# A change to a kernel

A Trainium2 kernel in raw Bass. Each change is traced through the code before it is run; then its result is given, and at the end why.

## The inputs

From the reference program:

~~~python
kernel_name = 'mk_prb_d1_jaxref_r8_e04012'
_drawn_inputs = setup_inputs
def setup_inputs(seed: int=0):
    np.random.seed(seed)
    _w = jnp.asarray
    def _L0_attn_setup():
        import jax, jax.numpy as jnp
        import numpy as np
        import math
        B, T, C = (4, 256, 128)
        N_HEAD = 16
        HEAD_DIM = C // N_HEAD
        key = jax.random.key(seed)
        k1, k2, k3, k4, k5 = jax.random.split(key, 5)
        s = 1.0 / math.sqrt(C)
        return {'x': jax.random.normal(k1, (B, T, C), dtype=jnp.float32), 'W_attn': jax.random.normal(k2, (3 * C, C), dtype=jnp.float32) * s, 'b_attn': jax.random.normal(k3, (3 * C,), dtype=jnp.float32) * 0.02, 'W_proj': jax.random.normal(k4, (C, C), dtype=jnp.float32) * s, 'b_proj': jax.random.normal(k5, (C,), dtype=jnp.float32) * 0.02}
    _L0_attn_in = _L0_attn_setup()
    def _L0_ffn_setup():
        import jax, jax.numpy as jnp
        import numpy as np
        N_EXPERT_CAPACITY = 2
        key = jax.random.key(seed)
        k1, k2, k3, k4 = jax.random.split(key, 4)
        B, S, D, E, F = (8, 128, 128, 8, 256)
        x = jax.random.normal(k1, (B, S, D), dtype=jnp.float32)
        choice_w = jax.random.uniform(k2, (E, D), dtype=jnp.float32, minval=-1.0, maxval=1.0) * (1.0 / np.sqrt(D))
        w1 = jax.random.uniform(k3, (E, D, F), dtype=jnp.float32, minval=-1.0, maxval=1.0) * (1.0 / np.sqrt(D))
        w2 = jax.random.uniform(k4, (E, F, D), dtype=jnp.float32, minval=-1.0, maxval=1.0) * (1.0 / np.sqrt(F))
        return {'x': x, 'choice_w': choice_w, 'w1': w1, 'w2': w2}
    _L0_ffn_in = _L0_ffn_setup()
    _d = {'L0_attn_x': _L0_attn_in['x'], 'L0_attn_W_attn': _L0_attn_in['W_attn'], 'L0_attn_b_attn': _L0_attn_in['b_attn'], 'L0_attn_W_proj': _L0_attn_in['W_proj'], 'L0_attn_b_proj': _L0_attn_in['b_proj'], 'L0_ffn_choice_w': _L0_ffn_in['choice_w'], 'L0_ffn_w1': _L0_ffn_in['w1'], 'L0_ffn_w2': _L0_ffn_in['w2']}
    _x0 = _d['L0_attn_x']
    _d['L0_attn_x'] = jax.random.normal(jax.random.fold_in(jax.random.key(seed), 1), (1, 2048, 128), dtype=_x0.dtype)
    del _x0
    return _d
def setup_inputs(seed=0):
    import zlib
    import numpy as np
    out = dict(_drawn_inputs(seed))
    spreads = {}
    factors = {'L0_attn_b_proj': 3.02}
    for name, (base, spread) in spreads.items():
        noise = np.random.default_rng([zlib.crc32(name.encode()), seed]).standard_normal(out[name].shape)
        drawn = base * np.exp(spread * noise) if base else spread * noise
        out[name] = jnp.asarray(drawn.astype(out[name].dtype))
    for name, factor in factors.items():
        out[name] = (out[name] * factor).astype(out[name].dtype)
    return out
~~~

## The kernel

This version passes the check below. Parts that the changes do not touch are left out, as marked.

~~~python
from contextlib import ExitStack
import concourse.bass as bass
from concourse import mybir
F32 = mybir.dt.float32
BF16 = mybir.dt.bfloat16
I32 = mybir.dt.int32
U32 = mybir.dt.uint32
F16 = mybir.dt.float16
ALU = mybir.AluOpType
ACT = mybir.ActivationFunctionType
AX = mybir.AxisListType
def block_kernel(nc, x, w_attn, b_attn, w_proj, b_proj, choice_w, w1, w2, out):
    T, C = x.shape[1], x.shape[2]
    P = 128
    NT = T // P
    H = 16
    D = C // H
    E, F = choice_w.shape[0], w1.shape[2]
    FH = F // P
    TOPK = T * 2 // E
    N = 512
    NC = T // N
    PIECES = [(0, N), (N, 2 * N), (2 * N, T)]
    NP = len(PIECES)
    TPC = N // P
    HG = 4
    G = H // HG
    SCALE = 1.0 / float(D) ** 0.5
    EPS = 1e-5
    BITS = 30
    INF = 3.0e38
    BOUND_LIMIT = 35.0 / SCALE / 1.02
    K_PART = [0, 0, 0, 1, 1, 2]
    Q_PART = [2, 0, 1, 0, 1, 0]
# ... lines 35 to 38 left out
    STEPS = []
    for _c in range(NC):
        _d = TPC * _c
# ... lines 42 to 45 left out
    NS = len(STEPS)
# ... lines 47 to 50 left out
    UNITS = [(k, p) for k in range(NS) for p in ([(0, 1)] if k in HALF_STEP else [(0,), (1,)])]
    NU = len(UNITS)
# ... lines 53 to 56 left out
    SB = 3
    PB = 4
# ... lines 59 to 62 left out
    RADIX = 2
    NV = (1 << RADIX) - 1
    ROUNDS = BITS // RADIX
    CROWDED = [k for k in range(NS) if k in CHUNK_END or len(STEPS[k + 1][2]) == 2]
    def next_free(at, apart=1):
        at += apart
        while at % NS in CROWDED:
# ... lines 70 to 72 left out
    while len(SEARCH_AT) <= ROUNDS:
# ... lines 74 to 82 left out
    LIST_AT = next_free(PACK_AT[-1], PACK_LAG)
    def clear_of_half(at):
        while at % NS in HALF_STEP or (at + 1) % NS in HALF_STEP:
            at += 1
        return at
    EXPERT_AT = LIST_AT + 5
    TURNS = {}
# ... lines 90 to 105 stand in the diff
    DP = 4
    PRE = NT // 2
    SEL_0 = PRE + 1
    PK_P, PK_N, PK_GATE, PK_W = 0, 1, 2, 5
    PIECE_N = NT // 4
    LAST_OF_CHUNK = [LAST_UNIT[CHUNK_END[c]] for c in range(NC)]
    LAST_OF_KEYS = [max(LAST_UNIT[k] for k in range(NS) for b in STEPS[k][1] if b[0] // TPC == c)
                    for c in range(NC)]
    ctx = ExitStack()
    with ctx:
        def sb(name, shape, dt=F32):
            return ctx.enter_context(nc.sbuf_tensor(name, shape, dt))
        def sem(name):
            return ctx.enter_context(nc.semaphore(name))
        x_sb = sb("x_sb", [P, NT, C])
        xn = sb("xn", [P, NT, C])
        xnT = sb("xnT", [P, T])
# ... lines 123 to 125 left out
        centre = sb("centre", [P, TPC])
        ident = sb("ident", [P, P])
        w_last = sb("w_last", [P, C])
        last_rec = sb("last_rec", [P, 2, 2 * HG])
        last_wide = sb("last_wide", [P, 2, 2 * HG, 32])
        w_rows = sb("w_rows", [P, 4, C])
        cw_rows = sb("cw_rows", [E, C])
        wT = sb("wT", [P, 4, C])
# ... lines 134 to 137 left out
        qT = sb("qT", [P, T])
        kT = sb("kT", [P, T])
        zeros = sb("zeros", [H, N], BF16)
        parts = sb("parts", [P, 2, 3, T], BF16)
        v_all = sb("v_all", [P, NT, C])
        v_grp = sb("v_grp", [P, 2, NT, HG, 32])
        k_aug = sb("k_aug", [HALF + KR, 2, T], BF16)
        q_aug = sb("q_aug", [HALF + KR, 2, T], BF16)
# ... lines 146 to 148 left out
        key_row = sb("key_row", [1, 2, PRE + NT, H])
        most_sq = sb("most_sq", [1, NT, H])
# ... lines 151 to 153 left out
        row_max = sb("row_max", [P, HG * NT])
        half_max = sb("half_max", [P, 2])
        row_shift = sb("row_shift", [P, NSH, HG * NT], BF16)
        NB = P // H
        head_sel = sb("head_sel", [P, 2 * P - H], BF16)
        bound = sb("bound", [P, 2, P])
        shift = sb("shift", [P, 2, P], BF16)
        m_space = sb("m_space", [P, T])
        causal = sb("causal", [P, P])
        probs = sb("probs", [P, PB, HG, N])
# ... lines 164 to 170 stand in the diff
        thr = sb("thr", [P, E])
        cand = sb("cand", [P, 2, 1 + NV, E])
        passed = sb("passed", [P, NV, E])
        above = sb("above", [P, NV, NT, E], BF16)
# ... lines 175 to 179 left out
        w2_x = sb("w2_x", [P, XB, FH, C])
# ... lines 181 to 205 left out
        X_AT = 2 * T
        assert NT * E * PK_W * (1 + SLOT_TILES) <= X_AT
# ... lines 208 to 211 left out
        y_exp = m_space[:, T // 2:T].rearrange("p (b t c) -> p b t c", b=2, t=SLOT_TILES)
        bank = [ctx.enter_context(nc.psum_tensor(f"bank{i}", [P, 2, N], F32)) for i in range(4)]
        scores = bank[:SB]
        acc = bank[3][:, 0]
        spare = bank[3][:, 1]
# ... lines 217 to 222 stand in the diff
        shift_rows = shift_dram.rearrange("g p a i t -> (g p a) i t")
        y_flat = y_dram.rearrange("g h r t -> (g h) r t")
        s_x = [sem(f"x_loaded{c}") for c in range(NC)]
        s_w = sem("weights_loaded")
# ... lines 227 to 276 left out
        s_exp = sem("probs_ready")
# ... lines 278 to 283 left out
        s_above = sem("candidates_compared")
        s_count = sem("tokens_above_counted")
        s_search = sem("threshold_step")
        s_route = sem("routing_tables_step")
# ... lines 288 to 299 left out
        s_xgT = sem("gathered_T_ready")
        s_hread = sem("hidden_copied")
        s_yexp = sem("expert_rows_ready")
        s_yfree = sem("expert_rows_buffer_free")
# ... lines 304 to 311 stand in the diff
        s_lden = sem("last_denominators_turned")
        s_lrec = sem("last_denominators_inverted")
        s_linv = sem("last_inverses_widened")
        s_lspread = sem("last_inverses_spread")
# ... lines 316 to 322 stand in the diff
        s_ha = sem("hidden_ready")
        s_mo = sem("expert_product")
        s_out = sem("output_tile_ready")
        s_done = sem("output_stored")
        last_project, last_den, last_spread = [scores[(NU * G - 3 + i) % SB] for i in range(SB)]
# ... lines 328 to 336 left out
        FIRST_SHIFTS = 2 + HG
        block = ctx.enter_context(nc.Block())
        def chunk(c):
            return slice(c * N, (c + 1) * N)
# ... lines 341 to 350 left out
        def first_shifts(queue, p):
            for a in reversed(range(2)):
                h = 2 * p + a
                queue.dma_start(q_aug[HALF * a + ROWS:HALF * a + ROWS + 1, p, chunk(0)],
                                shift[h:h + H * (TPC - 1) + 1:H, 0, :]).then_inc(s_stage_q[0], 16)
# ... lines 356 to 364 left out
        def _(sp):
# ... lines 366 to 376 left out
            with nc.allow_non_contiguous_dma("a bias per partition"):
                sp.dma_start(b_qk[:, :], b_attn[0:2 * C].rearrange("(i p) -> p i", p=P)).then_inc(s_bias, 16)
            sp.dma_start(b_v[:, :], b_attn[2 * C:3 * C].partition_broadcast(P)).then_inc(s_bias, 16)
            sp.dma_start(b_o[:, :], b_proj.partition_broadcast(P)).then_inc(s_bias, 16)
            sp.wait_ge(s_const, 2)
            sp.dma_start(shift_rows[:, 1:NSH, :].rearrange("h i (c t) -> h (i c) t", t=N),
                         zeros[:, :].unsqueeze(1).broadcast_to([H, (NSH - 1) * NC, N])).then_inc(s_shiftzero, 16)
# ... lines 384 to 390 left out
            def store_part(i, side, part):
                rows = [r for r, p in enumerate((K_PART, Q_PART)[side]) if p == part]
# ... lines 393 to 426 left out
            with sp.If(loose > 0):
# ... lines 428 to 434 left out
                with sp.Fori(0, G) as g:
                    sp.wait_ge(s_gsent, 16 * NSH * HG * g + 1)
                    for a in range(2):
                        if a == 1:
                            sp.wait_ge(s_gread, HG * NT * g + (2 * NT + 1))
                        for side, rows in enumerate((k_aug, q_aug)):
                            sp.dma_start(rows[PRODUCTS[0], :, :], product_dram[side, bass.ds(g, 1), :, a, :, :]
                                         .rearrange("g p r t -> r (g p) t")).then_inc(s_gstage, 16)
                    sp.wait_ge(s_gshift, g + 1)
                    with nc.allow_non_contiguous_dma("a query's shift from its partition into a row"):
                        for h in reversed(range(HG)):
                            for i in reversed(range(NSH)):
                                dst = shift_dram[bass.ds(g, 1), h // 2, h % 2, i, :]
                                sp.dma_start(dst.rearrange("g (n p) -> p (g n)", p=P),
                                             row_shift[:, i, h * NT:(h + 1) * NT]).then_inc(s_gsent, 16)
                sp.wait_ge(s_gsent, 16 * NSH * HG * G + 1)
                for c in range(2):
                    stage_q(sp, 0, chunk(c), s_restage)
                    stage_k(sp, 0, chunk(c), s_restage)
            sp.wait_ge(s_dram[2], 16 * N_PIECE_DMAS)
            for c in range(2, NC):
                stage_q(sp, 0, chunk(c), s_stage_q[c])
                stage_k(sp, 0, chunk(c), s_stage_k[c])
            for c in range(NC):
                sp.wait_ge(s_xn[c], 1)
            sp.dma_start(xn_dram.rearrange("(n p) c -> p n c", p=P), xn[:, :, :]).then_inc(s_xnsent, 16)
            sp.dma_start(total_dram.rearrange("(n p) c -> p n c", p=P), x_sb[:, :, :]).then_inc(s_basesent, 16)
            sp.wait_ge(s_wt, 1)
            sp.wait_ge(s_wlast_zero, 1)
# ... lines 464 to 469 stand in the diff
                    sp.dma_start(y_dram[bass.ds(g, 1), :, :, c * N:(c + 1) * N].rearrange("g h r t -> (g h r) t"),
                                 y_acc[:, c % 2, :]).then_inc(s_ysent[c % 2], 16)
                def load_y(c):
                    sp.wait_ge(s_ysent[c % 2], 16 * ((NC // 2) * g + c // 2 + 1) + 1)
                    cs = slice(c * N, (c + 1) * N)
                    sp.dma_start(y_den[:, c, :], y_flat[:, D, cs].rearrange("h (b t) -> h b t", b=DP))\
                      .then_inc(s_den[c], 16)
                    sp.dma_start(y_num[:, cs], y_flat[:, 0:D, cs]).then_inc(s_yload[c], 16)
                for c in range(NC - 1):
                    if not last:
                        sp.wait_ge(s_sready, NU * g + LAST_OF_CHUNK[c] + 1)
                        stage_q(sp, g + 1, chunk(c), s_stage_q[c])
# ... lines 482 to 484 left out
                    if last and c == 1:
                        cs = chunk(NC - 1)
                        sp.dma_start(y_den[0:OTHERS * DP, NC - 1, :],
# ... lines 488 to 493 stand in the diff
                        stage_k(sp, g + 1, chunk(c), s_stage_k[c])
                    sp.wait_ge(s_sready, NU * g + NU)
                    stage_q(sp, g + 1, chunk(NC - 1), s_stage_q[NC - 1])
                    send_y(NC - 1)
            for g in range(G):
                group(g, g == G - 1)
            sp.wait_ge(s_added, 16 * SLOT_TILES * E)
            total_t = total_dram.rearrange("(n p) c -> p n c", p=P)
            for c in range(NC):
                ns = slice(TPC * c, TPC * (c + 1))
                sp.dma_start(total[:, ns, :], total_t[:, ns, :]).then_inc(s_total[c], 16)
            o_t = out[0].rearrange("(n p) c -> p n c", p=P)
            outputs = [slice(TPC * c, TPC * (c + 1)) for c in range(NC - 1)]
            outputs += [slice(NT - TPC, NT - TPC // 2), slice(NT - TPC // 2, NT)]
            for i, ns in enumerate(outputs):
                sp.wait_ge(s_out, i + 1)
# ... lines 510 to 512 left out
        def _(pool):
# ... lines 514 to 519 left out
            pool.affine_select(out=ident[:, :], in_=ident[:, :], compare_op=ALU.not_equal, fill=1.0, base=0,
                               pattern=[[-1, P]], channel_multiplier=1).then_inc(s_ident, 1)
# ... lines 522 to 524 left out
            step(pool.memset(head_sel[:, :], 1.0))
            step(pool.affine_select(out=head_sel[:, :], in_=head_sel[:, :], compare_op=ALU.is_ge, fill=0.0,
                                    base=D * (P - H), pattern=[[-D, 2 * P - H]], channel_multiplier=1))
            pool.affine_select(out=head_sel[:, :], in_=head_sel[:, :], compare_op=ALU.is_ge, fill=0.0,
# ... lines 529 to 534 stand in the diff
            for c in range(NC):
                pool.wait_ge(s_xn[c], 1)
            step(pool.memset(future[:, :], 0.0))
            pool.affine_select(out=future[:, :], in_=future[:, :], compare_op=ALU.is_ge, fill=-INF, base=0,
                               pattern=[[-1, P]], channel_multiplier=1).then_inc(s_const, 1)
            step(pool.memset(tri[:, :], 1.0))
            pool.affine_select(out=tri[:, :], in_=tri[:, :], compare_op=ALU.is_gt, fill=0.0, base=0,
                               pattern=[[1, P]], channel_multiplier=-1).then_inc(s_const, 1)
            pool.iota(lane_int, [[1, P]], base=0, channel_multiplier=0)
            pool.iota(place[:, :, 0], [[0, NT]], base=0, channel_multiplier=1)
            step(pool.iota(place[:, :, 1], [[1, NT]], base=0, channel_multiplier=0))
            step(pool.tensor_copy(lane[:, :], lane_int))
            pool.memset(sel[:, :, :, :], 0.0)
            pool.memset(sel_sum[:, :, :, :, :], 0.0).then_inc(s_const, 1)
            pool.wait_ge(s_shiftzero, 16)
            pool.wait_ge(s_shiftsent[0], 16)
            stage_shifts(pool, 0, chunk(1), s_shifts_1)
# ... lines 552 to 557 stand in the diff
                pool.tensor_copy(payload[:, :, :, w], place[:, :, w].unsqueeze(2).broadcast_to([P, NT, E]))
            for i in range(3):
                pool.tensor_copy(payload[:, :, :, PK_GATE + i], half_gate[:, :, :]).then_inc(s_route, 1)
                pool.wait_ge(s_route, 2 + 2 * i)
                if i < 2:
                    pool.tensor_tensor(half_gate[:, :, :], half_gate[:, :, :], payload[:, :, :, PK_GATE + i],
                                       ALU.subtract)\
                        .then_inc(s_route, 1)
# ... lines 566 to 582 stand in the diff
                    pool.indirect_dma_start(x_got[:, i, t, :], None, xn_dram,
                                            bass.IndirectOffsetOnAxis(ap=token[:, e, t:t + 1], axis=0))\
                        .then_inc(s_got[i], 16)
            def fetch_weights(e):
# ... lines 587 to 589 left out
            pool.sem_inc(s_yfree, 2)
# ... lines 591 to 593 left out
            pool.dma_start(total_dram.rearrange("(n p) c -> p n c", p=P),
                           b_o[:, :].unsqueeze(1).broadcast_to([P, NT, C]), accum_op=ALU.add).then_inc(s_base, 16)
# ... lines 596 to 602 left out
            for e in range(E):
                pool.wait_ge(s_yexp, e + 2)
                if e >= 1:
                    pool.wait_ge(s_added, 16 * SLOT_TILES * e)
                    pool.sem_inc(s_yfree, 1)
                for t in range(SLOT_TILES):
                    pool.indirect_dma_start(total_dram, bass.IndirectOffsetOnAxis(ap=token[:, e, t:t + 1], axis=0),
                                            y_exp[:, e % 2, t, :], None, compute_op=ALU.add).then_inc(s_added, 16)
# ... lines 611 to 614 left out
        def _(act):
# ... lines 616 to 619 left out
            def copy_xnT(c):
                act.wait_ge(s_xt_ps, c + 1)
                act.activation(xnT[:, c * N:(c + 1) * N], flat(3 * (c % 2) + 2), ACT.Copy).then_inc(s_xt, 1)
            def square(c, side):
                act.wait_ge(s_cast[side][c], 1)
                act.activation(sq[:, side, chunk(c)], parts[:, side, 0, chunk(c)], ACT.Square).then_inc(s_sq, 1)
# ... lines 626 to 634 left out
            act.activation(wT[:, :, :], flat(0).rearrange("p (i c) -> p i c", i=4), ACT.Copy).then_inc(s_wt, 1)
# ... lines 636 to 682 left out
            act.sem_inc(s_exp, SB)
            act.sem_inc(s_pfree, PB)
# ... lines 685 to 690 left out
            def exponentials(g, u):
                k, pairs = UNITS[u]
                buf = scores[(NU * g + u) % SB]
                own = probs[:, (NS * g + k) % PB]
                act.wait_ge(s_sready, NU * g + u + 1)
                if u == FIRST_UNIT[k]:
                    act.wait_ge(s_pfree, NS * g + k + 1)
                if k in HALF_STEP:
                    src = buf[:, :, :].rearrange("q a (p n) -> q a p n", p=2)
                    dst = own[:, :, 0:N // 2].rearrange("q (p a) n -> q a p n", a=2)
                else:
                    src, dst = buf[:, :, :], own[:, 2 * pairs[0]:2 * pairs[0] + 2, :]
                act.activation(dst, src, ACT.Exp, scale=SCALE).then_inc(s_exp, 1)
# ... lines 704 to 710 left out
        def _(dve):
# ... lines 712 to 732 left out
            def value_rows(c):
                dve.wait_ge(s_v_ps, c + 1)
                dve.tensor_tensor(v_all[:, TPC * c:TPC * (c + 1), :],
                                  flat(VALUES_BANK[c]).rearrange("p (n c) -> p n c", n=TPC),
                                  b_v[:, :].unsqueeze(1).broadcast_to([P, TPC, C]), ALU.add).then_inc(s_v, 1)
            def remainder(c, side):
                dve.wait_ge(s_cast[side][c], 1)
                dve.scalar_tensor_tensor(out=(kT, qT)[side][:, chunk(c)], in0=flat(3 * (c % 2) + 1 - side),
                                         scalar=b_qk[:, 1 - side:2 - side], in1=parts[:, side, 0, chunk(c)],
                                         op0=ALU.add, op1=ALU.subtract).then_inc(s_rem[side][c], 1)
# ... lines 743 to 746 left out
            def third_part(side, a, b):
                for c in range(a // N, b // N):
                    dve.wait_ge(s_cast[side][c], 2)
                dve.tensor_tensor(parts[:, side, 2, a:b], (kT, qT)[side][:, a:b], parts[:, side, 1, a:b],
                                  ALU.subtract).then_inc(s_cast[side][b // N - 1], 1)
            def group_values(g):
# ... lines 753 to 756 left out
                src = v_all[:, :, HG * D * g:HG * D * (g + 1)].rearrange("p n (h d) -> p n h d", h=HG)
                dve.tensor_copy(v_grp[:, g % 2, :, :, 0:D], src).then_inc(s_vgrp, 1)
# ... lines 759 to 769 left out
            dve.scalar_tensor_tensor(out=centre[:, :], in0=mv[:, ns, 0], scalar=-1.0, in1=rstd[:, ns],
                                     op0=ALU.mult, op1=ALU.mult).then_inc(s_centre, 1)
# ... lines 772 to 796 left out
            rows = flat(0)[0:1, :].rearrange("o (s n h) -> o s n h", s=2, h=H)
# ... lines 798 to 812 left out
            dve.tensor_scalar(shift[:, :, :], bound[:, :, :], -1.02, None, ALU.mult).then_inc(s_shift, 1)
# ... lines 814 to 827 left out
            with dve.If(loose > 0):
                dve.sem_inc(s_gread, 1)
                dve.sem_inc(s_gsent, 1)
                with dve.Fori(0, G) as g:
                    with dve.Fori(0, 2) as a, dve.Fori(0, HG // 2) as p:
                        for n in range(NT):
                            dve.wait_ge(s_gscore, HG * NT * g + 2 * NT * a + NT * p + n + 1)
                            own = flat(n // TPC)[:, (n % TPC) * P:(n % TPC + 1) * P]
                            dve.tensor_tensor(own, own, future[:, :], ALU.add).then_inc(s_gstep, 1)
                            dve.wait_ge(s_gstep, 2 * HG * NT * g + 4 * NT * a + 2 * NT * p + 2 * n + 1)
# ... lines 838 to 843 left out
                            dve.wait_ge(s_gstep, 2 * HG * NT * g + 4 * NT * a + 2 * NT * p + 2 * n + 2)
                            dve.reduce_max(row_max[:, bass.ds(2 * NT * p + NT * a + n, 1)], half_max[:, 0:len(halves)], AX.X)\
                               .then_inc(s_gread, 1)
                    dve.wait_ge(s_gread, HG * NT * (g + 1) + 1)
                    dve.wait_ge(s_gsent, 16 * NSH * HG * g + 1)
                    dve.tensor_scalar(row_max[:, :], row_max[:, :], -1.0, None, ALU.mult).then_inc(s_gpart, 1)
# ... lines 850 to 859 left out
            dve.sem_inc(s_accfree, 1)
            dve.sem_inc(s_yexp, 1)
            for b in range(2):
                dve.sem_inc(s_ysent[b], 1)
# ... lines 864 to 881 left out
            def search_round(k):
                if k == 0:
                    search_step(dve.memset(cand[:, 0, 0, :], 0.0))
                if k in range(1, ROUNDS + 1):
# ... lines 886 to 892 left out
                    dst = new[:, 0, :] if k < ROUNDS else thr[:, :]
                    search_step(dve.reduce_max(dst, old.rearrange("p v e -> p e v"), AX.X))
                if k in range(ROUNDS):
                    own = cand[:, k % 2]
# ... lines 897 to 900 left out
                    dve.tensor_tensor(above[:, :, :, :],
                                      r_p[:, :, :].unsqueeze(1).broadcast_to([P, NV, NT, E]),
                                      own[:, 1:, :].unsqueeze(2).broadcast_to([P, NV, NT, E]), ALU.is_ge)\
                       .then_inc(s_above, 1)
            def select():
# ... lines 906 to 908 left out
                src, w, i = sel, 1, 0
                with nc.allow_low_precision(reason="counts up to the number of tiles"):
                    while w < NT:
                        dst = sel_sum[:, i % 2, :, :, :]
                        last = dve.tensor_tensor(dst[:, PRE:, :, :], src[:, PRE:PRE + NT + 1, :, :],
                                                 src[:, PRE - w:PRE + NT + 1 - w, :, :], ALU.add)
                        src, w, i = dst, 2 * w, i + 1
# ... lines 916 to 968 left out
            def expert(at):
                for _, e in turns_of("x", at):
                    dve.wait_ge(s_xgT_ps, e + 1)
                    dve.tensor_copy(xgT[:, :], spare).then_inc(s_xgT, 1)
                for f, e in turns_of("h", at):
                    dve.wait_ge(s_h, FH * e + f + 1)
                    dve.tensor_copy(hx[:, f, :], spare).then_inc(s_hread, 1)
                for f, e in turns_of("a", at):
                    dve.wait_ge(s_th, FH * e + f + 1)
                    dve.scalar_tensor_tensor(out=hT[:, f, :], in0=th[:, f, :], scalar=1.0, in1=hx[:, f, :],
                                             op0=ALU.add, op1=ALU.mult).then_inc(s_ha, 1)
                for half, e in turns_of("y", at):
                    if half == 1:
                        dve.wait_ge(s_mo, e + 1)
                        dve.wait_ge(s_yfree, e + 1)
                        own = gate[:, e, :]
                        dve.tensor_tensor(y_exp[:, e % 2, :, :], spare.rearrange("p (t c) -> p t c", t=SLOT_TILES),
                                          own.unsqueeze(2).broadcast_to([P, SLOT_TILES, C]), ALU.mult)\
                           .then_inc(s_yexp, 1)
            def mask(g, k):
# ... lines 989 to 991 left out
                own = probs[:, (NS * g + k) % PB].rearrange("q h (b n) -> q h b n", n=P)
                own = own[:, :, 0:TPC:TPC - 1, :] if len(places) == 2 else own[:, :, 0:1, :]
                for u in range(FIRST_UNIT[k], LAST_UNIT[k] + 1):
                    pairs = UNITS[u][1]
                    tile = own[:, 2 * pairs[0]:2 * pairs[-1] + 2]
                    dve.wait_ge(s_exp, NU * g + SB + u + 1)
                    dve.tensor_tensor(tile, tile, causal[:, :].unsqueeze(1).unsqueeze(1).broadcast_to(
                        [P, 2 * len(pairs), len(places), P]), ALU.min).then_inc(s_mask, 1)
            def invert(c):
# ... lines 1001 to 1018 stand in the diff
                link(dve.reciprocal(g_red[:, :], g_red[:, :]))
                dve.tensor_tensor(r_p[:, :, :], r_p[:, :, :], g_red[:, :].unsqueeze(2).broadcast_to([P, NT, E]),
                                  ALU.mult).then_inc(s_rp, 1)
            def group(g):
                mask(g, 0)
                if g == 0:
# ... lines 1025 to 1032 stand in the diff
                        dve.tensor_copy(y_acc[:, c % 2, :], acc).then_inc(s_accfree, 1)
                    if k + 1 < NS:
                        mask(g, k + 1)
                    search(NS * g + k)
                    route(NS * g + k)
                    expert(NS * g + k)
                    if k == VALUES_STEP and g + 1 < G:
# ... lines 1040 to 1049 stand in the diff
            for i in range(2):
                cs = slice(N // 2 * i, N // 2 * (i + 1))
# ... lines 1052 to 1058 stand in the diff
                cs = slice(N // 2 * i, N // 2 * (i + 1))
                dve.wait_ge(s_lspread, i + 1)
                dve.tensor_tensor(last_y[:, cs], last_y[:, cs], last_spread[:, i, 0:N // 2], ALU.mult)\
                   .then_inc(s_lnorm, 1)
            dve.wait_ge(s_total[NC - 1], 16)
            for i in range(2):
                dve.wait_ge(s_att, NC + i)
                dst = total[:, NT - TPC + 2 * i:NT - TPC + 2 * i + 2, :]
                dve.tensor_tensor(dst, dst, last_project[:, i, 0:2 * C].rearrange("p (n c) -> p n c", n=2), ALU.add)\
                   .then_inc(s_out, 1)
        @block.tensor
        def _(pe):
# ... lines 1071 to 1074 left out
            for i in range(4):
                pe.transpose(flat(0)[:, i * C:(i + 1) * C], w_rows[:, i, :], ident[:, :])
            pe.transpose(flat(1)[:, 0:E], cw_rows[:, :], ident[0:E, 0:E]).then_inc(s_wt_ps, 1)
            def transpose_xn(c):
# ... lines 1079 to 1081 left out
                for t in range(TPC):
                    last = pe.transpose(flat(3 * (c % 2) + 2)[:, t * P:(t + 1) * P], xn[:, TPC * c + t, :], ident[:, :])
# ... lines 1084 to 1156 left out
            with pe.If(loose > 0):
                with pe.Fori(0, G) as g:
                    with pe.Fori(0, 2) as a:
                        with pe.Fori(0, HG // 2) as p:
                            for b in range(NC):
                                with pe.Fori(0, TPC) as t:
                                    if b == 0:
                                        pe.wait_ge(s_gstage, 16 * 4 * g + 16 * 2 * a + 16 * 2)
                                    pe.wait_ge(s_gread, HG * NT * g + 2 * NT * a + NT * p + t + (TPC * b + 1))
# ... lines 1166 to 1172 left out
            def score(g, u):
# ... lines 1174 to 1183 left out
                pe.wait_ge(s_exp, NU * g + u + 1)
# ... lines 1185 to 1193 left out
            def values(g, k):
# ... lines 1195 to 1201 left out
                else:
                    pe.wait_ge(s_exp, NU * g + SB + LAST_UNIT[k] + 1)
# ... lines 1204 to 1209 left out
            def search(at):
                if at in SEARCH_AT[1:]:
                    k = SEARCH_AT.index(at)
                    pe.wait_ge(s_above, k)
                    pe.matmul(spare[:, 0:NV * NT * E], ones_pp[:, :], above[:, :, :, :].rearrange("p v n e -> p (v n e)"),
                              start=True, stop=True).then_inc(s_count, 1)
            def route(k):
                if k == RANK_AT:
                    pe.wait_ge(s_sel, 1)
                    own = sel[:, SEL_0:, :, :].rearrange("p n s e -> p (n s e)")
# ... lines 1220 to 1233 left out
            def expert(at):
                for _, e in turns_of("x", at):
                    if e == 0:
                        pe.wait_ge(s_token, 1)
                    pe.wait_ge(s_yexp, e + 1)
                    pe.wait_ge(s_got[e % XB], 16 * (SLOT_TILES + 2) * (e // XB + 1))
                    for t in range(SLOT_TILES):
                        last = pe.transpose(spare[:, t * P:(t + 1) * P], x_got[:, e % XB, t, :], ident[:, :])
                    last.then_inc(s_xgT_ps, 1)
                for f, e in turns_of("h", at):
# ... lines 1244 to 1247 left out
                    pe.matmul(spare, w1_x[:, e % XB, f * P:(f + 1) * P], xgT[:, :], start=True, stop=True)\
                      .then_inc(s_h, 1)
                for half, e in turns_of("y", at):
                    if half == 0:
                        pe.wait_ge(s_ha, FH * (e + 1))
                    for t in range(SLOT_TILES // 2 * half, SLOT_TILES // 2 * (half + 1)):
                        for f in range(FH):
                            last = pe.matmul(spare[:, t * C:(t + 1) * C], hT[:, f, t * P:(t + 1) * P],
                                             w2_x[:, e % XB, f, :], start=(f == 0), stop=(f == FH - 1))
                    if half == 1:
                        last.then_inc(s_mo, 1)
            def scores_ahead(g, k):
                for u in range(FIRST_UNIT[k] + LEAD, LAST_UNIT[k] + LEAD + 1):
                    if u < NU:
# ... lines 1262 to 1291 stand in the diff
                    pe.matmul(last_project[:, t // 2, (t % 2) * C:(t % 2 + 1) * C],
                              y_num[0:OTHERS * D, n * P:(n + 1) * P], wT[0:OTHERS * D, 3, :],
                              start=(t % 2 == 0), stop=False, skip_group_check=True)
            def group(g):
                for k in range(NS):
                    scores_ahead(g, k)
# ... lines 1298 to 1309 stand in the diff
            for g in range(G):
                group(g)
            last_y = y_acc[:, (NC - 1) % 2, :]
            pe.wait_ge(s_exp, SB + NU * G)
            for i in range(2):
# ... lines 1315 to 1321 stand in the diff
                pe.wait_ge(s_linv, i + 1)
                for t in range(2):
                    last = pe.matmul(last_spread[:, i, t * P:(t + 1) * P],
                                     last_wide[:, i, HG * t:HG * (t + 1), :].rearrange("p h m -> p (h m)"),
                                     ident[:, :], start=True, stop=True)
                last.then_inc(s_lspread, 1)
            pe.wait_ge(s_wlast, 16 * HG)
            for i in range(2):
                pe.wait_ge(s_lnorm, i + 1)
                for t in range(2):
                    n = 2 * i + t
                    last = pe.matmul(last_project[:, i, t * C:(t + 1) * C], last_y[:, n * P:(n + 1) * P], w_last[:, :],
# ... lines 1334 to 1353 left out
~~~

## The check

Each version is built for the chip and then run in the instruction-level simulator with its race detector on. The run must end, and the outputs must be finite and agree with the reference within bounds. A version can fail by a data race, a semaphore race, a deadlock, NaN or inf, wrong values, a read of memory that it has not written, or a refusal by the build. The simulator fills memory that was never written with NaN and refuses most reads of bytes that still belong to an earlier tile. The race detector takes semaphore waits and drains, with what follows from them, as order. Queue order serves between TensorE's matmuls and transposes, except in the row-tile case below; on another engine it does not order a compute instruction's write after an earlier compute instruction's read, whatever the distance. It also counts as data races, when nothing orders them, two engines on one PSUM bank and 32-partition quadrant, reads included; two matmuls from different row tiles of one tiling mode into one bank and quadrant; and two Pool instructions in which different Q7 cores both read or both write the same 16 partitions, the cores being counted from each operand's start partition. A wait on an engine's compute instruction covers its earlier compute instructions. Most reads of SBUF or PSUM bytes last written under another tensor's name are refused, padding included.

## Change 1, to the kernel above

~~~diff
--- before.py
+++ after.py
@@ -90,16 +90,16 @@
     _at = EXPERT_AT - 1
     for _e in range(E):
         for _d, _turn in ((0, ("x", 0)), (2, ("h", 0)), (4, ("h", 1)), (7, ("y", 0)), (9, ("y", 1))):
-            _at = clear_of_half(max(_at + (3 if _turn == ("y", 0) else 1), EXPERT_AT + 35 * _e // 4 + _d))
+            _at = clear_of_half(max(_at + (3 if _turn == ("y", 0) else 1), EXPERT_AT + 19 * _e // 2 + _d))
             TURNS.setdefault(_at, []).append((*_turn, _e))
             if _turn[0] == "h":
                 TURNS.setdefault(_at + 2, []).append(("a", _turn[1], _e))
     OTHERS = H - HG
-    INVERT_AT = {24: 0, 25: 1, 26: NC - 1, 27: 2}
-    SPREAD_ORDER = [0, 1, NC - 1, 2]
-    SPREAD_AT = [27, 28, 29, 30]
-    PROJECT_AT = [31, 32, 33]
-    assert max(TURNS) < NS * (G - 1) + SPREAD_AT[0]
+    INVERT_AT = {11: 0, 14: 1, 15: NC - 1, 25: 2}
+    DIVIDE_AT = {22: 0, 23: 1, 24: NC - 1, 30: 2}
+    PROJECT_AT = [NS - 4, NS - 2]
+    ADD_AT = [NS - 3, NS - 2]
+    assert max(TURNS) < NS * (G - 1) + PROJECT_AT[0]
     def turns_of(kind, at):
         return [(i, e) for what, i, e in TURNS.get(at, []) if what == kind]
     VALUES_STEP = NS - 5
@@ -164,7 +164,7 @@
         sq = probs[:, 0, :, :].rearrange("p h n -> p (h n)").bitcast(BF16).rearrange("p (s t) -> p s t", s=2)
         y_acc = sb("y_acc", [P, 2, N])
         y_num = qT
-        spread = kT[0:H * DP, 0:DP * P].rearrange("p (b m) -> p b m", b=DP)
+        y_inv = kT
         y_den = sb("y_den", [H * DP, NC, N // DP])
         g_red = sb("g_red", [P, NT])
         r_p = sb("r_p", [P, NT, E])
@@ -217,6 +217,7 @@
         product_dram = nc.dram_tensor("product_dram", [2, G, HG // 2, 2, ROWS, T], BF16, kind="Internal").ap()
         shift_dram = nc.dram_tensor("shift_dram", [G, HG // 2, 2, NSH, T], BF16, kind="Internal").ap()
         y_dram = nc.dram_tensor("y_dram", [G, HG, 32, T], F32, kind="Internal").ap()
+        inv_dram = nc.dram_tensor("inv_dram", [H, T], F32, kind="Internal").ap()
         xn_dram = nc.dram_tensor("xn_dram", [T, C], F32, kind="Internal").ap()
         total_dram = nc.dram_tensor("total_dram", [T, C], F32, kind="Internal").ap()
         part_rows = product_dram.rearrange("s g p a (d r) t -> s (g p a d) r t", d=D)
@@ -304,8 +305,6 @@
         s_added = sem("expert_rows_added")
         s_den = [sem(f"denominators_loaded{c}") for c in range(NC)]
         s_rec = [sem(f"denominators_inverted{c}") for c in range(NC)]
-        s_spread = sem("spread_ready")
-        s_recps = sem("inverses_spread")
         s_wlast_zero = sem("last_group_weights_zeroed")
         s_wlast = sem("last_group_weights_placed")
         s_lcopy = sem("last_sums_copied")
@@ -316,7 +315,9 @@
         s_lnorm = sem("last_sums_divided")
         s_total = [sem(f"total_loaded{c}") for c in range(NC)]
         s_yload = [sem(f"y_loaded{c}") for c in range(NC)]
-        s_y = sem("y_ready")
+        s_y = [sem(f"y_ready{c}") for c in range(NC)]
+        s_invsent = [sem(f"inverses_in_dram{c}") for c in range(NC)]
+        s_inv = [sem(f"inverses_spread{c}") for c in range(NC)]
         s_att = sem("projection_ready")
         s_h = sem("hidden_product")
         s_th = sem("tanh_ready")
@@ -464,6 +465,18 @@
             for h in range(HG):
                 sp.dma_start(w_last[32 * h:32 * h + D, :], wT[(OTHERS + h) * D:(OTHERS + h + 1) * D, 3, :])\
                   .then_inc(s_wlast, 16)
+            def spread_inverses(chunks):
+                for c in chunks:
+                    sp.wait_ge(s_rec[c], 1)
+                    rows = OTHERS if c == NC - 1 else H
+                    sp.dma_start(inv_dram[0:rows, chunk(c)].rearrange("h (b t) -> h b t", b=DP),
+                                 y_den[0:rows * DP, c, :]).then_inc(s_invsent[c], 16)
+                for c in chunks:
+                    sp.wait_ge(s_invsent[c], 16)
+                    rows = OTHERS if c == NC - 1 else H
+                    sp.dma_start(y_inv[0:rows * D, chunk(c)],
+                                 inv_dram[0:rows, chunk(c)].unsqueeze(1).broadcast_to([rows, D, N]))\
+                      .then_inc(s_inv[c], 16)
             def group(g, last):
                 def send_y(c):
                     sp.wait_ge(s_accfree, NC * g + c + 2)
@@ -488,6 +501,9 @@
                                      y_flat[0:OTHERS, D, cs].rearrange("h (b t) -> h b t", b=DP))\
                           .then_inc(s_den[NC - 1], 16)
                         sp.dma_start(y_num[0:OTHERS * D, cs], y_flat[0:OTHERS, 0:D, cs]).then_inc(s_yload[NC - 1], 16)
+                        spread_inverses([0, 1, NC - 1])
+                    if last and c == 2:
+                        spread_inverses([2])
                 if not last:
                     for c in range(NC):
                         sp.wait_ge(s_sready, NU * g + LAST_OF_KEYS[c] + 1)
@@ -529,6 +545,7 @@
                                base=D - 1 - D * (P - H), pattern=[[D, 2 * P - H]], channel_multiplier=-1)\
                 .then_inc(s_const, 1)
             pool.memset(v_grp[:, 0, :, :, D:], 1.0).then_inc(s_const, 1)
+            pool.memset(w_last[:, :], 0.0).then_inc(s_wlast_zero, 1)
             step(pool.memset(causal[:, :], INF))
             pool.affine_select(out=causal[:, :], in_=causal[:, :], compare_op=ALU.is_ge, fill=0.0, base=0,
                                pattern=[[1, P]], channel_multiplier=-1).then_inc(s_const, 1)
@@ -552,6 +569,7 @@
             for i in range(NP):
                 pool.wait_ge(s_dram[i], 16 * N_PIECE_DMAS)
             pool.wait_ge(s_rp, 1)
+            pool.wait_ge(s_above, ROUNDS - 2)
             pool.tensor_scalar(half_gate[:, :, :], r_p[:, :, :], 0.5, None, ALU.mult).then_inc(s_route, 1)
             pool.wait_ge(s_route, 1)
             for w in range(2):
@@ -566,17 +584,6 @@
                     pool.wait_ge(s_route, 3 + 2 * i)
             pool.sem_inc(s_payload, 1)
             pool.memset(v_grp[:, 1, :, :, D:], 1.0).then_inc(s_vones, 1)
-            pool.memset(w_last[:, :], 0.0).then_inc(s_wlast_zero, 1)
-            pool.memset(spread, 1.0).then_inc(s_route, 1)
-            pool.wait_ge(s_route, 7)
-            for i, (base, sign) in enumerate(((0, 1), (0, -1))):
-                pool.affine_select(out=spread.rearrange("p b (h d) -> p b h d", d=D),
-                                   in_=spread.rearrange("p b (h d) -> p b h d", d=D),
-                                   compare_op=ALU.is_ge, fill=0.0, base=base,
-                                   pattern=[[-sign, DP], [-sign * DP, H], [0, D]], channel_multiplier=sign)\
-                    .then_inc(s_route, 1)
-                pool.wait_ge(s_route, 8 + i)
-            pool.sem_inc(s_spread, 1)
             def fetch(e):
                 i = e % XB
                 for t in range(SLOT_TILES):
@@ -1001,18 +1008,17 @@
                 dve.wait_ge(s_den[c], 16)
                 own = y_den[0:(OTHERS if c == NC - 1 else H) * DP, c, :]
                 dve.reciprocal(own, own).then_inc(s_rec[c], 1)
-            def normalise(i):
-                c = SPREAD_ORDER[i]
-                dve.wait_ge(s_recps, i + 1)
+            def divide(c):
+                dve.wait_ge(s_inv[c], 16)
                 dve.wait_ge(s_yload[c], 16)
                 own = slice(0, (OTHERS if c == NC - 1 else H) * D)
-                dve.tensor_tensor(y_num[own, chunk(c)], y_num[own, chunk(c)], spare[own, :], ALU.mult)\
-                   .then_inc(s_y, 1)
-            def add_projection(c):
+                dve.tensor_tensor(y_num[own, chunk(c)], y_num[own, chunk(c)], y_inv[own, chunk(c)], ALU.mult)\
+                   .then_inc(s_y[c], 1)
+            def add_projection(c, src):
                 dve.wait_ge(s_att, c + 1)
                 dve.wait_ge(s_total[c], 16)
                 dst = total[:, TPC * c:TPC * (c + 1), :]
-                dve.tensor_tensor(dst, dst, spare.rearrange("p (n c) -> p n c", n=TPC), ALU.add).then_inc(s_out, 1)
+                dve.tensor_tensor(dst, dst, src.rearrange("p (n c) -> p n c", n=TPC), ALU.add).then_inc(s_out, 1)
             def router_softmax():
                 dve.wait_ge(s_lexp, 1)
                 link(dve.reduce_sum(g_red[:, :], r_p[:, :, :], AX.X))
@@ -1025,8 +1031,8 @@
                     router_softmax()
                 for k in range(NS):
                     c = STEPS[k][0]
-                    if k in PROJECT_AT and g == G - 1:
-                        add_projection(PROJECT_AT.index(k))
+                    if k in ADD_AT and g == G - 1:
+                        add_projection(ADD_AT.index(k), spare)
                     if k in CHUNK_END and NS * g + k < NS * G - 1:
                         dve.wait_ge(s_pfree, PB + NS * g + k + 1)
                         dve.wait_ge(s_ysent[c % 2], 16 * ((NC // 2) * g + c // 2) + 1)
@@ -1040,10 +1046,11 @@
                         group_values(g + 1)
                     if k in INVERT_AT and g == G - 1:
                         invert(INVERT_AT[k])
-                    if k in SPREAD_AT and g == G - 1:
-                        normalise(SPREAD_AT.index(k))
+                    if k in DIVIDE_AT and g == G - 1:
+                        divide(DIVIDE_AT[k])
             for g in range(G):
                 group(g)
+            add_projection(2, last_den[:, 1])
             last_y = y_acc[:, (NC - 1) % 2, :]
             dve.wait_ge(s_pfree, PB + NS * G)
             dve.wait_ge(s_ysent[(NC - 1) % 2], 16 * (NC // 2 * G - 1) + 1)
@@ -1052,7 +1059,7 @@
                 dve.tensor_copy(last_y[:, cs], acc[:, cs]).then_inc(s_lcopy, 1)
             for i in range(2):
                 dve.wait_ge(s_lden, i + 1)
-                dve.reciprocal(last_rec[:, i, :], last_den[:, i, 0:2 * HG]).then_inc(s_lrec, 1)
+                dve.reciprocal(last_rec[:, i, :], (last_den[:, 0], acc)[i][:, 0:2 * HG]).then_inc(s_lrec, 1)
                 dve.wait_ge(s_lrec, i + 1)
                 dve.tensor_copy(last_wide[:, i, :, :], last_rec[:, i, :].unsqueeze(2).broadcast_to([P, 2 * HG, 32]))                   .then_inc(s_linv, 1)
             for i in range(2):
@@ -1262,30 +1269,15 @@
                         score(g, u)
                     elif g + 1 < G:
                         score(g + 1, u - NU)
-            def spread_inverses(i):
-                c = SPREAD_ORDER[i]
-                pe.wait_ge(s_rec[c], 1)
-                if i == 0:
-                    pe.wait_ge(s_spread, 1)
-                    pe.wait_ge(s_yexp, E + 1)
-                else:
-                    pe.wait_ge(s_y, i)
-                w, rows = N // DP, (OTHERS if c == NC - 1 else H) * DP
-                for b in range(DP):
-                    last = pe.matmul(spare[:, b * w:(b + 1) * w], spread[0:rows, b, :], y_den[0:rows, c, :],
-                                     start=True, stop=True)
-                last.then_inc(s_recps, 1)
-            def project(c):
-                if c == 0:
-                    pe.wait_ge(s_y, NC)
-                else:
-                    pe.wait_ge(s_out, c)
+            def project(c, dst):
+                pe.wait_ge(s_y[c], 1)
                 for t in range(TPC):
                     n = TPC * c + t
-                    last = pe.matmul(spare[:, t * C:(t + 1) * C], y_num[:, n * P:(n + 1) * P], wT[:, 3, :],
+                    last = pe.matmul(dst[:, t * C:(t + 1) * C], y_num[:, n * P:(n + 1) * P], wT[:, 3, :],
                                      start=True, stop=True)
                 last.then_inc(s_att, 1)
             def project_others():
+                pe.wait_ge(s_y[NC - 1], 1)
                 pe.wait_ge(s_exp, SB + NU * G - 2)
                 for t in range(TPC):
                     n = NT - TPC + t
@@ -1298,12 +1290,15 @@
                     search(NS * g + k)
                     route(NS * g + k)
                     expert(NS * g + k)
-                    if k in SPREAD_AT and g == G - 1:
-                        spread_inverses(SPREAD_AT.index(k))
-                    if k in PROJECT_AT and g == G - 1:
-                        project(PROJECT_AT.index(k))
-                    if NS * g + k == NS * G - 1:
+                    if k == PROJECT_AT[0] and g == G - 1:
+                        pe.wait_ge(s_yexp, E + 1)
+                        project(0, spare)
+                    if k == PROJECT_AT[1] and g == G - 1:
+                        pe.wait_ge(s_out, 1)
+                        project(1, spare)
                         project_others()
+                        pe.wait_ge(s_exp, SB + NU * G - 1)
+                        project(2, last_den[:, 1])
                     values(g, k)
             for u in range(LEAD):
                 score(0, u)
@@ -1315,7 +1310,7 @@
                 pe.wait_ge(s_lcopy, i + 1)
                 for t in range(2):
                     n = 2 * i + t
-                    last = pe.matmul(last_den[:, i, HG * t:HG * (t + 1)], last_y[:, n * P:(n + 1) * P],
+                    last = pe.matmul((last_den[:, 0], acc)[i][:, HG * t:HG * (t + 1)], last_y[:, n * P:(n + 1) * P],
                                      ident[:, D:D + 32 * (HG - 1) + 1:32], start=True, stop=True)
                 last.then_inc(s_lden, 1)
             for i in range(2):
~~~

### Trace

1. The diff in order.
   - Expert turn spacing goes from 35/4 to 19/2. INVERT_AT changes; DIVIDE_AT, PROJECT_AT and ADD_AT replace the spread steps.
   - `y_inv = kT` replaces `spread`. `inv_dram` [16, 2048] is new.
   - `s_spread` and `s_recps` go. `s_y` becomes four semaphores; `s_invsent` and `s_inv` are new, four each.
   - SP gains `spread_inverses`, called at c == 1 and c == 2 of the last group.
   - Pool: the `w_last` memset moves early, a wait on `s_above` is added, and the spread-mask block goes.
   - DVE: `divide` reads `y_inv`, `add_projection` takes a source, and the last denominators split over `last_den[:, 0]` and `acc`.
   - PE: spreading matmuls go; `project(c, dst)` moves to two steps.

2. Constants. NC=4, NT=16, G=4, E=8, OTHERS=12, DP=4, ROUNDS=15. Chunk c has 4c full blocks and diagonal widths 512, 384, 256, 128. The mask code pairs places 0 and 3, so three diagonal steps per chunk fit: 3+7+11+15 gives NS=36. In chunk order the ends are 2, 9, 20, 35. PROJECT_AT=[32, 34], ADD_AT=[33, 34].

3. Turns. Expert 7 starts at EXPERT_AT+66 or slightly later, and its last half is at +75 or slightly later. The assert demands less than 108+32=140. EXPERT_AT depends on lines that are left out, so the assert cannot be evaluated. The order inside an expert holds: "a" is at h+2, and "y" half 0 is at least three steps after the second "h". For odd e the x turn would coincide with the earlier y1 (9 against 9), but `_at + 1` moves it on. PE also waits `s_yexp` e+1 before overwriting `spare`.

4. New memory `inv_dram`. For c=0 the write takes `y_den[0:64, 0, :]` into [16, 4, 128], row h, piece b, which is the inverse of `load_y`. SP waits `s_rec[c]` 1 first, so the reciprocal has finished. The Trainium skill's DMA page says that queue order does not order a dependent DMA and that the completion semaphore does; `sp.wait_ge(s_invsent[c], 16)` stands before the broadcast read. The broadcast [16, 8, 512] fills partitions h*8+d, matching `y_num` from `y_flat[:, 0:D, cs]`. For c=3 there are 12 rows, partitions 0..95, and `divide` uses the same 96.

5. Does `kT` still have users when SP writes it? The printed ones are `remainder` and `third_part` on DVE, the latter behind the `s_cast` waits. SP's wait on `s_rec` in the last group covers DVE's earlier instructions and what they waited for. Hidden aliases of the rest of `kT` cannot be judged; none is printed.

6. Can SP and DVE block each other? At c=1 SP waits `s_accfree` 4*3+3, posted by DVE at step 9, loads the other groups' chunk 3, then waits `s_rec` 0, 1, 3. DVE posts them at steps 11, 14 and 15, needing only `s_den` from DMAs issued before. The chunk 3 rows of groups 0..2 were sent earlier; `load_y(1)` waits `s_ysent[1]` 16*7+1, which covers six earlier sends on that semaphore. The call sites around lines 482-484 are left out, yet the loads stand by name ahead of the insertion. SP is then free for `send_y(2)` after step 20; DVE inverts 2 at step 25 and divides it at step 30. Divides 0, 1, 3 at steps 22..24 need DMAs that SP issues after step 15. No cycle.

7. `spare`. PE at step 32 waits `s_yexp` 9: one initial increment plus eight, the last from a turn before step 140. DVE's final read is thus done. `project(0, spare)` posts `s_att` 1; DVE at 33 adds and posts `s_out` 1; PE at 34 waits it and posts `s_att` 2; DVE at the head of 34 takes it. DVE issued mask(34) during step 33, so `values(g, 34)` is supplied. `s_total` needs `s_added`, which depends on Pool and the earlier expert rows only, and SP after its step 25 work.

8. Score buffers. `last_project` is the buffer of unit NU*G-3, `last_den` of NU*G-2, `last_spread` of NU*G-1. `project_others` waits `s_exp` SB+NU*G-2, covering unit NU*G-3; `project(2, last_den[:, 1])` waits SB+NU*G-1, covering NU*G-2. Can those exponentials run while PE stands at step 34? Scores are issued LEAD ahead, so unit NU*G-2 is out for any LEAD of at least 1. `s_pfree` for step 35 asks for values through step 31, and 33 are done. No later unit reuses either buffer.

9. The tail. DVE reads `last_den[:, 1]` after `s_att` 3. PE's i=0 denominators go to `last_den[:, 0]`, another bank. For i=1 PE writes `acc` only after `s_lcopy` 2, when both DVE copies have read it; DVE reads `acc` after `s_lden` 2. Final `s_att` values are 3+1 and 3+2, as `NC + i` asks. `s_out` reaches 1, 2, 3, then 4, 5 in output order. Every PSUM matmul result stays within one bank.

10. Pool's moved memset. SP waits `s_wlast_zero` before group 0, while Pool now stops for `s_above` 13, which needs the groups to run. The memset stands before that stop, so SP is not held. It writes only `w_last` and disturbs no `s_const` count.

11. Behind the stop stand, among others, `s_payload` and `s_vones`. DVE reaches `s_above` 13 at SEARCH_AT[12]. Does anything wait on `s_vones` sooner? Group 1's ones are first read at global step 36, and `group_values(1)` at 31 writes only 0:D. `next_free` has default spacing 1 and skips at most two kinds of crowded steps, so if the search uses the default, thirteen rounds end near step 20. The exact list and the `s_vones` wait are left out. Packing comes after the search, so `s_payload` can follow round 13.

12. `s_route`: half_gate gives 1, and the three-trip loop reaches 6; waits 7, 8, 9 go with their increments. No printed wait needs a larger number. The semaphore list grows by nine; the total cannot be formed.

13. Operands: both SBUF inputs of `divide` start at partition 0, and `add_projection` has one PSUM input. Both are legal by the engine pages.

14. The riskiest new access is the projection into `last_den[:, 1]` before the last steps finish; `pe.wait_ge(s_exp, SB + NU * G - 1)` closes it. The Pool stop before `s_vones` is the remaining doubt, together with hidden aliases of `kT`. No printed fault was found, so the forecast is a pass.

Verdict before the run: it passes the check (chance of passing: 79 in 100).

### Result

The version passed the check. It also gave the right result on a Trainium2 chip.

## Why change 1 passed

A near version deadlocked:

~~~text
DeadlockException: Deadlock detected!
simulate(): machine quiescent with 26 timeline(s) still parked — deadlock:
  core 0 I-2275: parked on SemWait { wait: SyncWait { sync_type: semaphore, id: 186, ant_name: Some("y_sent0"), wait_mode: sem_ge_imm, wait_value: Some(17), wait_reg: None }, receive_overhead_ns: 7 }
  core 0 I-281: parked on SemWait { wait: SyncWait { sync_type: semaphore, id: 220, ant_name: Some("last_group_weights_zeroed"), wait_mode: sem_ge_imm, wait_value: Some(1), wait_reg: None }, receive_overhead_ns: 0 }
[cut]
~~~

From that version to this one:

~~~diff
--- before.py
+++ after.py
@@ -546,4 +546,5 @@
                 .then_inc(s_const, 1)
             pool.memset(v_grp[:, 0, :, :, D:], 1.0).then_inc(s_const, 1)
+            pool.memset(w_last[:, :], 0.0).then_inc(s_wlast_zero, 1)
             step(pool.memset(causal[:, :], INF))
             pool.affine_select(out=causal[:, :], in_=causal[:, :], compare_op=ALU.is_ge, fill=0.0, base=0,
@@ -584,5 +585,4 @@
             pool.sem_inc(s_payload, 1)
             pool.memset(v_grp[:, 1, :, :, D:], 1.0).then_inc(s_vones, 1)
-            pool.memset(w_last[:, :], 0.0).then_inc(s_wlast_zero, 1)
             def fetch(e):
                 i = e % XB
~~~

The easiest break is a circular wait in the first group. SP stands at `sp.wait_ge(s_wlast_zero, 1)` before `group(0, ...)`, so it sends no accumulator until Pool has zeroed `w_last`. Change 1 also makes Pool stop at `pool.wait_ge(s_above, ROUNDS - 2)`, which is 13.

In the near version the memset stood after that stop. Its message shows I-281 parked on `last_group_weights_zeroed` >= 1 and I-2275 on `y_sent0` >= 17. The code identifies them as likely SP's wait and DVE's `dve.wait_ge(s_ysent[c % 2], 16 * ((NC // 2) * g + c // 2) + 1)` at g = 0, c = 2. The start value is 1, so 17 needs the 16 of chunk 0's send, and SP has not begun sending.

DVE takes that wait before `search` in the same step, so the thirteenth comparison never comes and Pool's stop never opens. Pool's own line lies in the cut part of the message, so that link is read from the code.

Here `pool.memset(w_last[:, :], 0.0).then_inc(s_wlast_zero, 1)` precedes the stop. SP passes, sends chunk 0, and DVE's search reaches 13. The deciding rule comes from the code: an increment must not stand behind a wait whose own supply needs that increment.

The trace in hindsight. The forecast was right. Step 10 decided it: it set `s_wlast_zero` against Pool's new stop and found the memset ahead of it. 

Step 14 ranked the projection into `last_den[:, 1]` as riskiest and did not name the memset. Step 11 estimated the search's end from left-out lines; the message fits, since DVE parked at chunk 2's end before round thirteen. Step 6 relied on left-out call sites, and step 2 derived 36 steps from left-out lines. The pass settles the doubts over `s_vones` and over hidden aliases of `kT` for the checker's run; the chip's right result is reported separately.

To carry over. When a new wait is put into an in-order engine stream, list every increment that follows it and check that no other engine needs one of them before it can supply the awaited count.
